# A change to a kernel

A Trainium2 kernel in raw Bass. Each change is traced through the code before it is run; then its result is given, and at the end why.

## The inputs

From the reference program:

~~~python
kernel_name = 'mk_adj_resnorm_d2_adj_r2_da5f37'
~~~

The reference program's inputs, by name, type and shape:

~~~text
x: float32 [6144, 128]
adj: float32 [6144, 6144]
L0_gnn_u: float32 [6144, 2]
L0_gnn_W1: float32 [128, 128]
L0_gnn_b1: float32 [128]
L0_gnn_W2: float32 [128, 128]
L0_gnn_b2: float32 [128]
L0_gnn_Wg: float32 [256, 128]
L0_gnn_bg: float32 [128]
L0_gnn_Wn: float32 [128, 2]
L0_gnn_bn: float32 [2]
L0_gnn_g_in: float32 [128]
L0_gnn_b_in: float32 [128]
L0_gnn_g_out: float32 [128]
L0_gnn_b_out: float32 [128]
L1_gnn_weight: float32 [128, 128]
L1_gnn_bias: float32 [128]
~~~

## The kernel

This version passes the check below. Parts that the changes do not touch are left out, as marked.

~~~python
from contextlib import ExitStack
import concourse.bass as bass
from concourse import mybir
F32 = mybir.dt.float32
F32R = mybir.dt.float32r
BF16 = mybir.dt.bfloat16
ALU = mybir.AluOpType
ACT = mybir.ActivationFunctionType
P = 128
BLK = 4
CW = BLK * P
GW = BLK * CW
HW = GW // 2
RING = 5
SPLITS = 4
AREA = 2 * CW
WHOLE_FIRST = {0: range(12)}
WHOLE_SECOND = ()
ADD_ON_PE = 4
SUBTRACT_ON_DVE = 4
ON_DVE_FROM = 11
LN_EPS = 1e-5
U_EPS = 1e-10
MIN_NORM = 1e-15
MIN_NORM2 = 1e-30
MAX_NORM = 0.996
ATANH_CLIP = 0.9999998807907104
ATANH_MAX_NORM = 3.1063027
SERIES_BELOW2 = 0.0025
def known(c):
    return max(0, c - 1 if c >= CLOSE else c - 2)
def first_layer_row(c, nch):
    both, single = list(range(known(c))), list(range(known(c), nch))
    out = []
    for k in range(nch):
        if (2 * (k + 1) * known(c) + nch) // (2 * nch) > (2 * k * known(c) + nch) // (2 * nch):
            out.append((c, both.pop(0), True, True))
        else:
            out.append((c, single.pop(0), True, False))
    return out
def second_layer(nch):
    a, b = nch - 2, nch - 1
    opening = ([(0, q) for q in range(a)] + [(1, q) for q in range(a)] + [(0, a), (1, a)]
               + [(2, q) for q in range(4)] + [(0, b)] + [(2, q) for q in range(4, 8)] + [(1, b)]
               + [(2, q) for q in range(8, nch)])
    rows, left = [0, 1, 2], list(range(3, nch))
    while left:
        rows.append(left.pop(0))
        if left:
            rows.append(left.pop())
    tiles = opening + [(c, q) for c in rows[3:] for q in range(known(c), nch)]
    return [(c, q, False, True) for c, q in tiles], rows
LATE = 6
STORE_AFTER = 15
RELOAD_AFTER = 4
CLOSE = 12
DVE_FIRST = {"m2m": (5, 0), "part": (4, 2), "gate": (3, 0), "q": (7, 0), "fuse": (9, 5), "stats1": (9, 7),
             "nm1": (10, 9), "resid": (10, 9), "curv0": (14, 3), "affine": (11, 10), "stats2": (13, 10),
             "curv1": (18, 13), "nm2": (14, 12), "curv2": (18, 13), "tc": (20, 15), "k": (20, 19), "beta": (22, 21),
             "xtl": (24, 22)}
ACT_FIRST = {"mx": (2, 0), "tq": (9, 2), "tanh": (9, 5), "y1": (13, 10), "x1": (19, 14), "x1t": (19, 21),
             "ln": (20, 16), "scale": (21, 21), "xth": (24, 23)}
PE_FIRST = {"l0": (2, 0), "tr": (14, 12), "mx": (21, 19)}
DVE_SECOND = {"take": 3, "floor": 7, "norms": 11, "add": 15, "mean": 18}
ACT_SECOND = {"relu": 7, "tanh": 14, "norm": 21}
PE_SECOND = {"turn": 2}
def split_homes(halves, nch):
    n2 = 2 * nch * nch
    pairs = {("ring", i): (0, n2 * 9) for i in range(SPLITS)}
    pairs.update({("early", i): (0, 2 * nch * (6 if i < 2 else 10)) for i in range(4)})
    pairs.update({("late", i): (n2, n2 * 9) for i in range(6)})
    free = {k: a for k, (a, b) in pairs.items()}
    home, wait, last = {}, {}, {}
    for m in halves:
        k = min((k for k in pairs if m < pairs[k][1]), key=lambda k: (free[k], k))
        home[m], wait[m] = k, free[k]
        free[k], last[k] = m + 1, m
    return home, wait, last
def build(nc, x, adjT, u, w1, b1, w2, b2, wg, bg, wn, bn, g_in, b_in, g_out, b_out, w_hyp, b_hyp, out):
    N = x.shape[0] * x.shape[1] // P
    NCH = N // CW
    NB = N // P
    assert NCH == 12
    again, ROWS = second_layer(NCH)
    TILES = [t for c in range(NCH) for t in first_layer_row(c, NCH)] + again
    NT = len(TILES)
    N2 = NCH * NCH
    ORDER = {c: o for o, c in enumerate(ROWS)}
    ENDS = [2 * (1 + max(n for n in range(N2, NT) if TILES[n][0] == c)) for c in ROWS]
    FIRST = {(c, l2): min(n for n, t in enumerate(TILES) if t[0] == c and t[3 if l2 else 2] and (n < N2 or known(c) == 0 or not l2))
             for c in range(NCH) for l2 in (False, True) if not l2 or known(c)}
    PART_ROWS = [c for c in range(NCH) if known(c)]
    LASTBOTH = {c: max(n for n in range(N2) if TILES[n][0] == c and TILES[n][3]) for c in PART_ROWS}
    START2 = {c: min(n for n in range(N2, NT) if TILES[n][0] == c) for c in range(NCH)}
    STOP2 = {c: max(n for n in range(N2, NT) if TILES[n][0] == c) for c in range(NCH)}
    WHOLE = {n for n, (c, q, l1, l2) in enumerate(TILES) if n < N2 and q in WHOLE_FIRST.get(c, ())
             or n >= N2 and q in WHOLE_SECOND}
    HALVES = [m for m in range(2 * NT) if m // 2 not in WHOLE]
    SPLIT_COUNT = {m: i + 1 for i, m in enumerate(HALVES)}
    HOME, FREE, LAST_USE = split_homes(HALVES, NCH)
    with ExitStack() as ctx:
        def sb(name, shape, dt=F32):
            return ctx.enter_context(nc.sbuf_tensor(name, shape, dt))
        A = sb("A", [P, RING, GW])
        AH = sb("AH", [P, SPLITS, HW], F32R)
        AL = sb("AL", [P, SPLITS, HW], F32R)
        FULL = sb("FULL", [P, 3, CW])
        XGH = sb("XGH", [P, N], F32R)
        XGL = sb("XGL", [P, N], F32R)
        XTH = sb("XTH", [P, N], F32R)
        XTL = sb("XTL", [P, N], F32R)
        PART = sb("PART", [P, len(PART_ROWS), CW])
        XR = sb("XR", [P, CW])
        XNT = sb("XNT", [P, CW])
        GB = sb("GB", [P, CW])
        TH = sb("TH", [P, CW])
        FU = sb("FU", [P, CW])
        X1 = sb("X1", [P, CW])
        X1T = sb("X1T", [P, CW])
        HY = sb("HY", [P, CW])
        JUNK = sb("JUNK", [P, 2 * CW], BF16)
        IW = sb("IW", [P, P + 2])
        ident = IW[:, 0:P]
        RX = sb("RX", [P, 2 * P])
        RS = sb("RS", [P, 3 * P])
        RM = sb("RM", [P, P + 1])
        GINC = sb("GINC", [P, 1])
        BINC = sb("BINC", [P, 1])
        GOUT = sb("GOUT", [P, P])
        BOUT = sb("BOUT", [P, P])
        HB = sb("HB", [P, P])
        HBC = sb("HBC", [P, 1])
        BNB = sb("BNB", [P, 2])
        BP = sb("BP", [P, CW], BF16)
        BR = sb("BR", [P, CW], BF16)
        ones = sb("ones", [P, P], BF16)
        NHALF = sb("NHALF", [P, 2 * BLK])
        NEG = sb("NEG", [P, BLK])
        B4 = PART[:, 0, :]
        WH = PART[:, 1, 0:P]
        U = sb("U", [P, NB * 2])
        LG = sb("LG", [P, 2, BLK, 2])
        TOP = sb("TOP", [P, 2, BLK])
        SM = sb("SM", [P, 2, BLK])
        GATE = sb("GATE", [P, NB])
        GATET = sb("GATET", [NB, P])
        BS = sb("BS", [P, BLK, 6])
        MVP = sb("MVP", [P, 3, BLK, 2])
        VP = sb("VP", [P, 3, BLK])
        RSP = sb("RSP", [P, 3, BLK])
        NMP = sb("NMP", [P, 3, BLK])
        MV1 = sb("MV1", [P, BLK, 2])
        MV2 = sb("MV2", [P, BLK, 2])
        MV3 = sb("MV3", [P, 2, BLK, 2])
        small = {n: sb("r_" + n, [P, BLK]) for n in (
            "v1", "rs1", "nm1", "v2", "rs2", "nm2", "sq",
            "m2", "pxy", "m2m", "minv", "t", "q", "th", "tq", "rsc", "x2", "w", "uu", "a", "b", "den", "num", "ax", "bw",
            "bb", "rk", "ra", "alpha", "beta")}
        pair = {n: sb("p_" + n, [P, 2 * BLK]) for n in ("n", "inv", "t", "tc", "ser", "la", "lb", "k")}
        SR = sb("SR", [P, 2, 2 * BLK])
        SINV = sb("SINV", [P, 2, 2 * BLK])
        third = {n: sb("e_" + n, [P, 2, BLK]) for n in ("w", "nr", "t", "th", "rc", "cf", "coef", "v", "rs", "nm")}
        y2 = sb("y2", [P, 1])
        hbs = sb("hbs", [P, 5])
        PS = ctx.enter_context(nc.psum_tensor("PS", [P, 8, CW], F32))
        E = PS[:, 4:8, :]
        xnt_dram = nc.dram_tensor("xnt_scratch", [NCH * P, CW], F32).ap()
        gate_dram = nc.dram_tensor("gate_scratch", [NCH, CW], F32).ap()
        x1_dram = nc.dram_tensor("x1_scratch", [NCH * P, CW], F32).ap()
        S = {}
        for name in (
                "ld0", "ld1", "ld2", "ld3", "ld4", "ld5", "hi", "lo", "used",
                "xin0", "xin1", "xin2", "urow", "norm_vecs", "weights", "vecs", "const", "ident_ready",
                "gum1", "gum2", "gumbel", "pre_v", "pre_rs", "pre_nm", "pre_y", "pre_tr", "pre_xt", "pre_x",
                "gate_arg", "gate_exp", "gates", "xgf", "xgh", "xgl", "gate_tr", "gate_rows", "gate_stored",
                "xnt_stored0", "xnt_stored1", "epi_in",
                "hb_sq", "hb_norm", "hb_tanh", "hb_ready", "y2_ready", "rm_psum", "rm_ready", "wt_scaled", "bias_ready",
                "s1_gated", "l0_mm", "tanh", "v1", "rs1", "nm1", "y1", "v2", "rs2", "nm2", "x1_ready", "x1_stored",
                "x1_tr", "x1t", "mx", "sq1", "m2m", "minv", "q", "tq", "n8", "inv8", "tc", "lns", "alphabeta", "scaled",
                "h", "xth", "xtl", "part_saved",
                "s2_taken", "s2_tr", "coef", "relu", "sq3", "s2max", "s2inv", "n3", "th3", "x1_back", "v3", "rs3", "nm3", "res",
                "res_stored", "dve_link", "pool_link"):
            S[name] = ctx.enter_context(nc.semaphore("s_" + name))
        block = ctx.enter_context(nc.Block())
        class Link:
            def __init__(self, eng, s, nop=False):
                self.eng, self.s, self.nop, self.n = eng, s, nop, 0
            def __call__(self, ins):
                self.n += 1
                ins.then_inc(self.s, 1)
                self.eng.wait_ge(self.s, self.n)
                if self.nop:
                    self.eng.nop(nofuse=True)
        def wait_n(eng, name, value):
            if value > 0:
                eng.wait_ge(S[name], value)
        def b4(ap):
            return ap.rearrange("p (o d) -> p o d", o=1).to_broadcast([P, BLK, P])
        def v4(ap):
            return ap.rearrange("p (b d) -> p b d", b=BLK)
        def blk(t):
            return slice(t * P, (t + 1) * P)
        def xcols(c):
            return slice(c * CW, (c + 1) * CW)
        XIN = (XR, FU, GB)
        YB = (TH, X1)
        XNTB = (XNT, X1T)
        TAKEN = (GB, XNT)
        RELU = (TH, HY)
        RESULT = (XR, X1T, FU, X1)
        def tbank(k):
            return PS[:, 4 + 3 * (k % 2), :]
        def xbanks(k):
            return PS[:, 5:7, :] if k % 2 == 0 else PS[:, 2:4, :]
        def xcell(k, t):
            return xbanks(k)[:, t // 2, (t % 2) * (P + 2):(t % 2) * (P + 2) + P + 2]
        def xlogits(k):
            return xbanks(k)[:, :, 0:2 * (P + 2)].rearrange("p b (i c) -> p b i c", c=P + 2)[:, :, :, P:P + 2]
        def gate_cols(k):
            return slice(k * BLK, (k + 1) * BLK)
        def area(m, ring, first_features, second_features):
            kind, i = HOME[m]
            if kind == "ring":
                return ring[:, i, :]
            at, features = (i + 2, second_features) if kind == "early" else (i, first_features)
            return features[:, at * AREA:(at + 1) * AREA]
        def high(m):
            return area(m, AH, XGH, XTH)
        def low(m):
            return area(m, AL, XGL, XTL)
        def whole(q):
            return FULL[:, q % 3, :]
        def rows_at(c):
            front = c - 1 if 1 <= c <= NCH else None
            back = c - 2 if 2 <= c <= NCH + 1 else None
            return front, back
        def first_places(table):
            out = {}
            for c in range(1, NCH + 2):
                for event, after in table.items():
                    out.setdefault(2 * NCH * c + after[c > LATE], []).append((event, c))
            return out
        def second_places(table):
            out = {}
            for o, end in enumerate(ENDS):
                for event, after in table.items():
                    out.setdefault(end + after, []).append((event, o))
            return out
        def last_place(*tables):
            return max(max(t) for t in tables) + 1
        @block.sync
        def _(sp):
            def load_x(k):
                if k >= 3:
                    sp.wait_ge(S["pre_y"], k - 2)
                sp.dma_start(XIN[k % 3][:, :], x[k * P:(k + 1) * P, :]).then_inc(S[f"xin{k % 3}"], 16)
            def store_xnt(k):
                sp.wait_ge(S["pre_xt"], k + 1)
                sp.dma_start(xnt_dram[k * P:(k + 1) * P, :], XNTB[k % 2][:, :]).then_inc(S[f"xnt_stored{k % 2}"], 16)
            def load_a(n):
                c, q = TILES[n][:2]
                if n >= RING:
                    if n - RING in WHOLE:
                        sp.wait_ge(S["used"], 2 * (n - RING + 1))
                    else:
                        sp.wait_ge(S["lo"], SPLIT_COUNT[2 * (n - RING) + 1])
                row = (c * NCH + q) * P
                sp.dma_start(A[:, n % RING, :], adjT[row:row + P, :]).then_inc(S[f"ld{n % RING}"], 16)
            def load_front(f):
                wait_n(sp, "l0_mm", f)
                wait_n(sp, "v2", f)
                sp.dma_start(GB[:, :], gate_dram[f:f + 1, :].partition_broadcast(P)).then_inc(S["epi_in"], 16)
                sp.dma_start(XNT[:, :], xnt_dram[f * P:(f + 1) * P, :]).then_inc(S["epi_in"], 16)
                sp.dma_start(XR[:, :], x[f * P:(f + 1) * P, :]).then_inc(S["epi_in"], 16)
            def store_x1(f):
                sp.wait_ge(S["x1_ready"], f + 1)
                sp.dma_start(x1_dram[f * P:(f + 1) * P, :], X1[:, :]).then_inc(S["x1_stored"], 16)
            def reload(o):
                c = ROWS[o]
                if o == 0:
                    sp.wait_ge(S["x1_stored"], 16 * NCH)
                    sp.wait_ge(S["v2"], NCH)
                if o == 1:
                    sp.wait_ge(S["mx"], NCH)
                if o == 2:
                    sp.wait_ge(S["x1_ready"], NCH)
                if o == 3:
                    sp.wait_ge(S["x1_tr"], NCH)
                if o >= 4:
                    sp.wait_ge(S["res_stored"], 16 * (o - 3))
                sp.dma_start(RESULT[o % 4][:, :], x1_dram[c * P:(c + 1) * P, :]).then_inc(S["x1_back"], 16)
            def store(o):
                c = ROWS[o]
                sp.wait_ge(S["res"], o + 1)
                sp.dma_start(out[c * P:(c + 1) * P, :], RESULT[o % 4][:, :]).then_inc(S["res_stored"], 16)
            load_x(0)
            for t, v in ((GINC, g_in), (BINC, b_in)):
                sp.dma_start(t[:, :], v.rearrange("(p o) -> p o", o=1)).then_inc(S["norm_vecs"], 16)
            sp.dma_start(U[:, :], u).then_inc(S["urow"], 16)
            sp.dma_start(BNB[:, :], bn.partition_broadcast(P)).then_inc(S["urow"], 16)
            sp.dma_start(IW[:, P:P + 2], wn).then_inc(S["norm_vecs"], 16)
            load_x(1)
            load_x(2)
            load_a(0)
            for t, v in ((HB[:, :], b_hyp), (B4[:, 0:P], b1), (B4[:, P:2 * P], bg), (B4[:, 2 * P:3 * P], b2), (B4[:, 3 * P:], b1),
                         (GOUT[:, :], g_out), (BOUT[:, :], b_out)):
                sp.dma_start(t, v.partition_broadcast(P)).then_inc(S["vecs"], 16)
            sp.dma_start(HBC[:, :], b_hyp.rearrange("(p o) -> p o", o=1)).then_inc(S["vecs"], 16)
            for t, v in ((RX[:, 0:P], w1), (RX[:, P:2 * P], wg[0:P, :]), (RS[:, 0:P], w2),
                         (RS[:, P:2 * P], wg[P:2 * P, :]), (RS[:, 2 * P:3 * P], w2), (WH, w_hyp)):
                sp.dma_start(t, v).then_inc(S["weights"], 16)
            load_a(1)
            load_x(3)
            load_a(2)
            load_x(4)
            load_a(3)
            store_xnt(0)
            store_xnt(1)
            for n in range(4, NCH):
                store_xnt(n - 2)
                if n + 1 < NCH:
                    load_x(n + 1)
                load_a(n)
            for k in range(NCH - 2, NCH):
                store_xnt(k)
                load_a(k + 2)
            load_a(NCH + 2)
            for n in range(NCH + 3, NT):
                c, k = n // NCH, n % NCH
                if n == 16:
                    sp.wait_ge(S["gate_rows"], 1)
                    sp.dma_start(gate_dram.rearrange("c (t p) -> (c t) p", p=P), GATET[:, :]).then_inc(S["gate_stored"], 16)
                if n == 17:
                    sp.wait_ge(S["gate_stored"], 16)
                    sp.wait_ge(S["xnt_stored0"], 16 * (NCH // 2))
                    sp.wait_ge(S["xnt_stored1"], 16 * (NCH // 2))
                    load_front(0)
                if c >= 2 and c <= NCH + 1 and k == 0:
                    store_x1(c - 2)
                if 1 <= c < NCH and k == 10:
                    load_front(c)
                for o, end in enumerate(ENDS):
                    if n == end // 2 + STORE_AFTER:
                        store(o)
                    if n == end // 2 + RELOAD_AFTER:
                        reload(o)
                load_a(n)
            for o, end in enumerate(ENDS):
                if end // 2 + RELOAD_AFTER >= NT:
                    reload(o)
            for o, end in enumerate(ENDS):
                if end // 2 + STORE_AFTER >= NT:
                    store(o)
            sp.wait_ge(S["res_stored"], 16 * NCH)
        @block.gpsimd
        def _(pool):
            g = nc.gpsimd
            r = {k: v[:, :] for k, v in small.items()}
            link = Link(pool, S["pool_link"], nop=True)
            g.memset(ident, 0.0).then_inc(S["ident_ready"], 1)
            g.memset(ones[:, :], 1.0)
            g.memset(NHALF[:, :], -0.5)
            g.memset(NEG[:, :], -1.0)
            g.memset(BP[:, :], 0.0).then_inc(S["const"], 1)
            pool.wait_ge(S["ident_ready"], 1)
            g.affine_select(out=ident, in_=ident, compare_op=ALU.not_equal, fill=1.0, base=0,
                            pattern=[[-1, P]], channel_multiplier=1).then_inc(S["ident_ready"], 1)
            pool.wait_ge(S["const"], 1)
            def rstd_pre(k):
                pool.wait_ge(S["pre_v"], k + 1)
                pool.nop(nofuse=True)
                g.tensor_tensor(RSP[:, k % 3, :], VP[:, k % 3, :], NHALF[:, 0:BLK], ALU.pow).then_inc(S["pre_rs"], 1)
            for k in range(6):
                rstd_pre(k)
            pool.wait_ge(S["hb_sq"], 1)
            pool.nop(nofuse=True)
            link(g.tensor_scalar(hbs[:, 1:2], hbs[:, 0:1], MIN_NORM2, None, ALU.max))
            link(g.tensor_tensor(hbs[:, 2:3], hbs[:, 1:2], NHALF[:, 0:1], ALU.pow))
            g.tensor_tensor(hbs[:, 3:4], hbs[:, 1:2], hbs[:, 2:3], ALU.mult).then_inc(S["hb_norm"], 1)
            for k in range(6, 10):
                rstd_pre(k)
            pool.wait_ge(S["hb_tanh"], 1)
            pool.nop(nofuse=True)
            link(g.tensor_scalar(hbs[:, 4:5], hbs[:, 4:5], MAX_NORM, None, ALU.min))
            link(g.tensor_tensor(hbs[:, 4:5], hbs[:, 4:5], hbs[:, 2:3], ALU.mult))
            link(g.tensor_tensor(HB[:, :], HB[:, :], hbs[:, 4:5].to_broadcast([P, P]), ALU.mult))
            g.tensor_tensor(HBC[:, :], HBC[:, :], hbs[:, 4:5], ALU.mult).then_inc(S["hb_ready"], 1)
            for k in range(10, NCH):
                rstd_pre(k)
            def pow_half(after, count, dst, src, done):
                pool.wait_ge(S[after], count)
                pool.nop(nofuse=True)
                g.tensor_tensor(dst, src, NHALF[:, 0:src.shape[-1]], ALU.pow).then_inc(S[done], 1)
            def first(event, c):
                front, back = rows_at(c)
                if event == "m2m" and back is not None:
                    pow_half("m2m", back + 1, r["minv"], r["m2m"], "minv")
                if event == "stats1" and front is not None:
                    pow_half("v1", front + 1, r["rs1"], r["v1"], "rs1")
                if event == "stats2" and front is not None:
                    pow_half("v2", front + 1, r["rs2"], r["v2"], "rs2")
                if event == "curv2":
                    part = slice(0 if front is not None else BLK, 2 * BLK if back is not None else BLK)
                    pow_half("n8", c, pair["inv"][:, part], pair["n"][:, part], "inv8")
            def second(event, o):
                e = {k: t[:, o % 2, :] for k, t in third.items()}
                sr, sinv = SR[:, o % 2, :], SINV[:, o % 2, :]
                if event == "floor" and o >= ON_DVE_FROM:
                    pow_half("s2max", o + 1 - ON_DVE_FROM, sinv, sr, "s2inv")
                if event == "floor" and o < ON_DVE_FROM:
                    pool.wait_ge(S["sq3"], o + 1)
                    pool.nop(nofuse=True)
                    link(g.tensor_scalar(sr, sr, MIN_NORM2, None, ALU.max))
                    link(g.tensor_tensor(sinv, sr, NHALF[:, :], ALU.pow))
                    link(g.tensor_tensor(e["nr"], sinv[:, BLK:], sr[:, BLK:], ALU.mult))
                    link(g.tensor_scalar(e["w"], sinv[:, 0:BLK], ATANH_MAX_NORM, 1.0, ALU.mult, ALU.min))
                    link(g.tensor_tensor(e["nr"], e["nr"], e["w"], ALU.mult))
                    g.tensor_scalar(e["t"], e["nr"], MIN_NORM, None, ALU.max).then_inc(S["n3"], 1)
                    pool.wait_ge(S["n3"], o + 1)
                    pool.nop(nofuse=True)
                    link(g.tensor_tensor(e["rc"], e["t"], NEG[:, :], ALU.pow))
                    pool.wait_ge(S["th3"], o + 1)
                    pool.nop(nofuse=True)
                    link(g.tensor_scalar(e["cf"], e["th"], MAX_NORM, None, ALU.min))
                    link(g.tensor_tensor(e["cf"], e["cf"], e["rc"], ALU.mult))
                    g.tensor_tensor(e["coef"], e["cf"], e["w"], ALU.mult).then_inc(S["coef"], 1)
                if event == "add":
                    pow_half("v3", o + 1, e["rs"], e["v"], "rs3")
            events, results = first_places(DVE_FIRST), second_places(DVE_SECOND)
            for m in range(last_place(events, results)):
                for event, c in events.get(m, []):
                    first(event, c)
                for event, o in results.get(m, []):
                    second(event, o)
        @block.scalar
        def _(act):
            a = nc.scalar
            r = {k: v[:, :] for k, v in small.items()}
            act.wait_ge(S["gum1"], 1)
            a.activation(U[:, :], U[:, :], ACT.Ln).then_inc(S["gum2"], 1)
            act.wait_ge(S["gum1"], 2)
            a.activation(U[:, :], U[:, :], ACT.Ln).then_inc(S["gum2"], 1)
            def normalize(k):
                act.wait_ge(S["pre_nm"], k + 1)
                wait_n(act, "pre_tr", k - 1)
                for t in range(BLK):
                    last = a.activation(YB[k % 2][:, blk(t)], XIN[k % 3][:, blk(t)], ACT.Identity,
                                        bias=NMP[:, k % 3, t:t + 1], scale=RSP[:, k % 3, t:t + 1])
                last.then_inc(S["pre_y"], 1)
            def transposed(k):
                if k == 0:
                    act.wait_ge(S["norm_vecs"], 48)
                act.wait_ge(S["pre_tr"], k + 1)
                wait_n(act, "pre_x", k - 1)
                wait_n(act, f"xnt_stored{k % 2}", 16 * (k // 2))
                a.activation(XNTB[k % 2][:, :], tbank(k), ACT.Identity, bias=BINC[:, 0:1],
                             scale=GINC[:, 0:1]).then_inc(S["pre_xt"], 1)
            def gate_exp(k):
                act.wait_ge(S["gate_arg"], k + 1)
                a.activation(LG[:, k % 2, :, :], LG[:, k % 2, :, :], ACT.Exp).then_inc(S["gate_exp"], 1)
            def gated(k):
                act.wait_ge(S["gates"], k + 1)
                wait_n(act, "used", 2 * (k - 2))
                wait_n(act, "xgl", k - 2)
                for t in range(BLK):
                    last = a.activation(whole(k)[:, blk(t)], xcell(k, t)[:, 0:P], ACT.Copy,
                                        scale=GATE[:, k * BLK + t:k * BLK + t + 1])
                last.then_inc(S["xgf"], 1)
            def gated_high(k):
                act.wait_ge(S["xgf"], k + 1)
                a.activation(XGH[:, xcols(k)], whole(k), ACT.Copy).then_inc(S["xgh"], 1)
            def split_high(m):
                n, h = m // 2, m % 2
                if n in WHOLE:
                    return
                if h == 0:
                    act.wait_ge(S[f"ld{n % RING}"], 16 * (n // RING + 1))
                wait_n(act, "used", FREE[m])
                a.activation(high(m), A[:, n % RING, h * HW:(h + 1) * HW], ACT.Copy).then_inc(S["hi"], 1)
            def hyp_setup(k):
                if k == 1:
                    act.wait_ge(S["vecs"], 128)
                    a.activation(JUNK[:, 0:P], HB[:, :], ACT.Square, accum_out=hbs[:, 0:1]).then_inc(S["hb_sq"], 1)
                if k == 4:
                    act.wait_ge(S["hb_norm"], 1)
                    a.activation(hbs[:, 4:5], hbs[:, 3:4], ACT.Tanh).then_inc(S["hb_tanh"], 1)
                if k == 7:
                    act.wait_ge(S["hb_ready"], 1)
                    a.activation(JUNK[:, 0:P], HB[:, :], ACT.Square, accum_out=y2[:, 0:1]).then_inc(S["y2_ready"], 1)
            normalize(0)
            normalize(1)
            transposed(0)
            normalize(2)
            gate_exp(0)
            transposed(1)
            gated(0)
            gate_exp(1)
            for k in range(NCH):
                if k + 2 < NCH:
                    transposed(k + 2)
                if k + 1 < NCH:
                    gated(k + 1)
                if k + 3 < NCH:
                    normalize(k + 3)
                gated_high(k)
                if k + 2 < NCH:
                    gate_exp(k + 2)
                hyp_setup(k)
            act.wait_ge(S["gate_tr"], 1)
            a.activation(GATET[:, :], PS[0:NB, 7, 0:P], ACT.Copy).then_inc(S["gate_rows"], 1)
            def first(event, c):
                front, back = rows_at(c)
                if event == "mx" and back is not None:
                    act.wait_ge(S["mx"], back + 1)
                    wait_n(act, "xtl", back)
                    a.activation(v4(HY[:, :]), E[:, :, 0:P], ACT.Copy)
                    for t in range(BLK):
                        a.activation(JUNK[:, blk(t)], E[:, t, 0:P], ACT.Square, accum_out=small["m2"][:, t:t + 1])
                    a.activation(r["pxy"], E[:, :, P], ACT.Copy).then_inc(S["sq1"], 1)
                if event == "tq" and back is not None:
                    act.wait_ge(S["q"], back + 1)
                    a.activation(r["th"], r["q"], ACT.Tanh).then_inc(S["tq"], 1)
                if event == "tanh" and front is not None:
                    act.wait_ge(S["l0_mm"], front + 1)
                    a.activation(v4(TH[:, :]), E[:, :, P:2 * P], ACT.Tanh, scale=0.5).then_inc(S["tanh"], 1)
                if event == "y1" and front is not None:
                    act.wait_ge(S["nm1"], front + 1)
                    for t in range(BLK):
                        last = a.activation(FU[:, blk(t)], FU[:, blk(t)], ACT.Identity, bias=small["nm1"][:, t:t + 1],
                                            scale=small["rs1"][:, t:t + 1])
                    last.then_inc(S["y1"], 1)
                if event == "x1" and front is not None:
                    act.wait_ge(S["nm2"], front + 1)
                    wait_n(act, "x1_stored", 16 * front)
                    for t in range(BLK):
                        last = a.activation(X1[:, blk(t)], FU[:, blk(t)], ACT.Identity, bias=small["nm2"][:, t:t + 1],
                                            scale=small["rs2"][:, t:t + 1])
                    last.then_inc(S["x1_ready"], 1)
                if event == "x1t" and front is not None:
                    act.wait_ge(S["x1_tr"], front + 1)
                    a.activation(X1T[:, :], E[:, 0, :], ACT.Copy).then_inc(S["x1t"], 1)
                if event == "ln":
                    part = slice(0 if front is not None else BLK, 2 * BLK if back is not None else BLK)
                    act.wait_ge(S["tc"], c)
                    a.activation(pair["la"][:, part], pair["tc"][:, part], ACT.Ln, bias=1.0, scale=1.0)
                    a.activation(pair["lb"][:, part], pair["tc"][:, part], ACT.Ln, bias=1.0, scale=-1.0).then_inc(S["lns"], 1)
                if event == "scale" and back is not None:
                    act.wait_ge(S["alphabeta"], back + 1)
                    for t in range(BLK):
                        a.activation(HY[:, blk(t)], HY[:, blk(t)], ACT.Copy,
                                     scale=small["alpha"][:, t:t + 1]).then_inc(S["scaled"], 1)
                if event == "xth" and back is not None and back not in WHOLE_SECOND:
                    act.wait_ge(S["h"], back + 1)
                    act.wait_ge(S["used"], 2 * NCH * back)
                    a.activation(XTH[:, xcols(back)], HY[:, :], ACT.Copy).then_inc(S["xth"], 1)
            def result(event, o):
                i = o % 2
                if event == "relu":
                    act.wait_ge(S["s2_tr"], o + 1)
                    if o == 1:
                        act.wait_ge(S["h"], NCH)
                    wait_n(act, "v3", o - 1)
                    a.activation(RELU[i][:, :], E[:, i, :], ACT.Relu).then_inc(S["relu"], 1)
                    for t in range(BLK):
                        a.activation(JUNK[:, blk(t)], E[:, i, blk(t)], ACT.Square, accum_out=SR[:, i, t:t + 1])
                    act.wait_ge(S["relu"], o + 1)
                    for t in range(BLK):
                        last = a.activation(JUNK[:, blk(BLK + t)], RELU[i][:, blk(t)], ACT.Square, accum_out=SR[:, i, BLK + t:BLK + t + 1])
                    last.then_inc(S["sq3"], 1)
                if event == "tanh":
                    act.wait_ge(S["n3"], o + 1)
                    a.activation(third["th"][:, i, :], third["t"][:, i, :], ACT.Tanh).then_inc(S["th3"], 1)
                if event == "norm":
                    act.wait_ge(S["nm3"], o + 1)
                    for t in range(BLK):
                        last = a.activation(RESULT[o % 4][:, blk(t)], RESULT[o % 4][:, blk(t)], ACT.Identity,
                                            bias=third["nm"][:, i, t:t + 1], scale=third["rs"][:, i, t:t + 1])
                    last.then_inc(S["res"], 1)
            act.wait_ge(S["rm_psum"], 1)
            a.activation(RM[:, :], PS[:, 4, 0:P + 1], ACT.Copy).then_inc(S["rm_ready"], 1)
            events, results = first_places(ACT_FIRST), second_places(ACT_SECOND)
            for m in range(2 * NCH, max(2 * NT, last_place(events, results))):
                if m < 2 * NT:
                    split_high(m)
                for event, c in events.get(m, []):
                    first(event, c)
                for event, o in results.get(m, []):
                    result(event, o)
        @block.vector
        def _(dve):
            v = nc.vector
            r = {k: t[:, :] for k, t in small.items()}
            link = Link(dve, S["dve_link"])
            dve.wait_ge(S["urow"], 32)
            v.tensor_scalar(U[:, :], U[:, :], U_EPS, 1.0, ALU.max, ALU.min).then_inc(S["gum1"], 1)
            def stats(src, mv, var, done):
                for t in range(BLK):
                    last = v.bn_stats(BS[:, t, :], src[:, blk(t)])
                link(last)
                dve.nop(nofuse=True)
                for t in range(BLK):
                    last = v.bn_aggr(mv[:, t, :], BS[:, t, :])
                link(last)
                v.tensor_scalar(var, mv[:, :, 1], LN_EPS, None, ALU.add).then_inc(S[done], 1)
            def neg_mean(mv, rs, nm, done):
                v.scalar_tensor_tensor(out=nm, in0=mv[:, :, 0], scalar=-1.0, in1=rs, op0=ALU.mult,
                                       op1=ALU.mult).then_inc(S[done], 1)
            def stats_pre(k):
                dve.wait_ge(S[f"xin{k % 3}"], 16 * (k // 3 + 1))
                wait_n(dve, "pre_rs", k - 2)
                stats(XIN[k % 3], MVP[:, k % 3, :, :], VP[:, k % 3, :], "pre_v")
            def neg_mean_pre(k):
                dve.wait_ge(S["pre_rs"], k + 1)
                wait_n(dve, "pre_y", k - 2)
                neg_mean(MVP[:, k % 3, :, :], RSP[:, k % 3, :], NMP[:, k % 3, :], "pre_nm")
            def gate_begin(k):
                lg, top = LG[:, k % 2, :, :], TOP[:, k % 2, :]
                dve.wait_ge(S["pre_x"], k + 1)
                link(v.tensor_tensor(lg.rearrange("p (b i) c -> p b i c", b=2), xlogits(k),
                                     U[:, k * 2 * BLK:(k + 1) * 2 * BLK].rearrange("p (b i c) -> p b i c", b=2, c=2), ALU.add))
                link(v.tensor_tensor(top, lg[:, :, 0], lg[:, :, 1], ALU.max))
                v.tensor_tensor(lg, lg, top.rearrange("p (b o) -> p b o", o=1).to_broadcast([P, BLK, 2]),
                                ALU.subtract).then_inc(S["gate_arg"], 1)
            def gate_end(k):
                lg, top, sm, gate = LG[:, k % 2, :, :], TOP[:, k % 2, :], SM[:, k % 2, :], GATE[:, gate_cols(k)]
                dve.wait_ge(S["gate_exp"], k + 1)
                link(v.tensor_tensor(sm, lg[:, :, 0], lg[:, :, 1], ALU.add))
                link(v.reciprocal(sm, sm))
                link(v.tensor_tensor(lg, lg, sm.rearrange("p (b o) -> p b o", o=1).to_broadcast([P, BLK, 2]), ALU.mult))
                link(v.tensor_tensor(top, lg[:, :, 1], lg[:, :, 0], ALU.is_gt))
                link(v.tensor_tensor(top, top, lg[:, :, 1], ALU.add))
                v.tensor_tensor(gate, top, lg[:, :, 1], ALU.subtract).then_inc(S["gates"], 1)
            def gated_low(k):
                dve.wait_ge(S["xgh"], k + 1)
                v.tensor_tensor(XGL[:, xcols(k)], whole(k), XGH[:, xcols(k)].bitcast(F32),
                                ALU.subtract).then_inc(S["xgl"], 1)
            def split_low(m):
                n, h = m // 2, m % 2
                if n in WHOLE:
                    return
                dve.wait_ge(S["hi"], SPLIT_COUNT[m])
                v.tensor_tensor(low(m), A[:, n % RING, h * HW:(h + 1) * HW], high(m).bitcast(F32),
                                ALU.subtract).then_inc(S["lo"], 1)
            def prepare():
                dve.wait_ge(S["weights"], 16 * 6)
                v.tensor_scalar(RX[:, 0:P], RX[:, 0:P], 0.5, None, ALU.mult)
                v.tensor_scalar(RS[:, 0:P], RS[:, 0:P], -0.5, None, ALU.mult).then_inc(S["wt_scaled"], 1)
                dve.wait_ge(S["vecs"], 128)
                dve.wait_ge(S["const"], 1)
                link(v.tensor_tensor(B4[:, 0:P], B4[:, 0:P], B4[:, 2 * P:3 * P], ALU.subtract))
                v.tensor_scalar(B4[:, 0:P], B4[:, 0:P], 0.5, None, ALU.mult)
                link(v.tensor_scalar(B4[:, 3 * P:], B4[:, 3 * P:], 0.5, None, ALU.mult))
                for row in (0, 32):
                    v.tensor_copy(BP[row:row + 1, :], B4[row:row + 1, :])
                    link(v.tensor_copy(BR[:, :], B4[:, :]))
                    link(v.tensor_tensor(B4[:, :], B4[:, :], BR[:, :], ALU.subtract))
                v.tensor_copy(BP[64:65, :], B4[64:65, :]).then_inc(S["bias_ready"], 1)
            stats_pre(0)
            dve.wait_ge(S["gum2"], 1)
            v.tensor_scalar(U[:, :], U[:, :], -1.0, U_EPS, ALU.mult, ALU.add).then_inc(S["gum1"], 1)
            stats_pre(1)
            neg_mean_pre(0)
            dve.wait_ge(S["gum2"], 2)
            v.scalar_tensor_tensor(out=U[:, :].rearrange("p (b k) -> p b k", k=2),
                                   in0=U[:, :].rearrange("p (b k) -> p b k", k=2), scalar=-1.0,
                                   in1=BNB[:, :].rearrange("p (o k) -> p o k", o=1).to_broadcast([P, NB, 2]),
                                   op0=ALU.mult, op1=ALU.add).then_inc(S["gumbel"], 1)
            stats_pre(2)
            neg_mean_pre(1)
            dve.wait_ge(S["gumbel"], 1)
            gate_begin(0)
            neg_mean_pre(2)
            gate_end(0)
            stats_pre(3)
# ... lines 675 to 713 left out
            def first(event, c):
# ... lines 715 to 732 left out
                if event == "fuse" and front is not None:
                    dve.wait_ge(S["tanh"], front + 1)
                    link(v.scalar_tensor_tensor(out=v4(FU[:, :]), in0=v4(TH[:, :]), scalar=1.0, in1=E[:, :, 0:P],
                                                op0=ALU.add, op1=ALU.mult))
# ... lines 737 to 806 left out
            def result(event, o):
                i, c = o % 2, ROWS[o]
                e = {k: t[:, i, :] for k, t in third.items()}
                if event == "take":
                    dve.wait_ge(S["used"], ENDS[o])
                    wait_n(dve, "s2_tr", o - 1)
                    acc = PS[:, o % 4, :]
# ... lines 814 to 826 left out
                if event == "add":
# ... lines 828 to 836 left out
                    for t in range(BLK):
                        last = v.scalar_tensor_tensor(out=RESULT[o % 4][:, blk(t)], in0=RELU[i][:, blk(t)],
                                                      scalar=e["coef"][:, t:t + 1], in1=RESULT[o % 4][:, blk(t)],
                                                      op0=ALU.mult, op1=ALU.add)
                    link(last)
                    stats(RESULT[o % 4], MV3[:, i, :, :], e["v"], "v3")
                if event == "mean":
                    dve.wait_ge(S["rs3"], o + 1)
                    wait_n(dve, "res", o - 1)
                    neg_mean(MV3[:, i, :, :], e["rs"], e["nm"], "nm3")
            events, results = first_places(DVE_FIRST), second_places(DVE_SECOND)
            for m in range(2 * NCH, max(2 * NT, last_place(events, results))):
                if m < 2 * NT:
                    split_low(m)
                for event, c in events.get(m, []):
# ... lines 852 to 855 left out
        def _(pe):
# ... lines 857 to 859 left out
            def transposes(k):
                pe.wait_ge(S["pre_y"], k + 1)
                wait_n(pe, "pre_xt", k - 1)
                for t in range(BLK):
                    last = p.transpose(tbank(k)[:, blk(t)], YB[k % 2][:, blk(t)], ident)
                last.then_inc(S["pre_tr"], 1)
            def rows_and_logits(k):
                pe.wait_ge(S["pre_xt"], k + 1)
                wait_n(pe, "xgf", k - 1)
                for t in range(BLK):
                    last = p.matmul(xcell(k, t), XNTB[k % 2][:, blk(t)], IW[:, :], start=True, stop=True)
                last.then_inc(S["pre_x"], 1)
            def product(acc, hi, lo, q, t, m, start, stop):
                st = slice(q * CW + t * P, q * CW + (t + 1) * P)
                if m // 2 in WHOLE:
                    return p.matmul(acc, whole(q)[:, blk(t)], A[:, m // 2 % RING, t * CW:(t + 1) * CW], start=start, stop=stop)
                mv = slice((t % 2) * CW, (t % 2 + 1) * CW)
                p.matmul(acc, hi[:, st], high(m)[:, mv], start=start, stop=False)
                p.matmul(acc, hi[:, st], low(m)[:, mv], start=False, stop=False)
                return p.matmul(acc, lo[:, st], high(m)[:, mv], start=False, stop=stop)
# ... lines 880 to 974 left out
            def turn(o):
                i = o % 2
                pe.wait_ge(S["s2_taken"], o + 1)
                if o < 2:
                    pe.wait_ge(S["sq1"], NCH)
                else:
                    pe.wait_ge(S["sq3"], o - 1)
                for t in range(BLK):
                    last = p.transpose(E[:, i, blk(t)], TAKEN[i][:, blk(t)], ident)
                last.then_inc(S["s2_tr"], 1)
            events, results = first_places(PE_FIRST), second_places(PE_SECOND)
            for m in range(2 * NCH, max(2 * NT, last_place(events, results))):
                if m < 2 * NT:
                    half(m)
                for event, c in events.get(m, []):
# ... lines 990 to 992 left out
_INS = ["x", "adjT", "u", "w1", "b1", "w2", "b2", "wg", "bg", "wn", "bn", "g_in", "b_in", "g_out", "b_out",
        "w_hyp", "b_hyp"]
def kernel(**inputs):
# ... lines 996 to 1012 left out
    for name in _INS:
        a = np.ascontiguousarray(host[name])
        arrays[f"in_{name}_dram"] = a
        args.append(nc.dram_tensor(f"in_{name}_dram", a.shape, mybir.dt.from_np(a.dtype), kind="ExternalInput").ap())
    args.append(nc.dram_tensor("out_0_dram", (nch * P, CW), F32, kind="ExternalOutput").ap())
# ... lines 1018 to 1022 left out
~~~

## The check

Each version is built for the chip and then run in the instruction-level simulator with its race detector on. The run must end, and the outputs must be finite and agree with the reference within bounds. A version can fail by a data race, a semaphore race, a deadlock, NaN or inf, wrong values, a read of memory that it has not written, or a refusal by the build. The simulator fills memory that was never written with NaN and refuses most reads of bytes that still belong to an earlier tile.

## Change 1, to the kernel above

~~~diff
--- before.py
+++ after.py
@@ -51,7 +51,6 @@
     tiles = opening + [(c, q) for c in rows[3:] for q in range(known(c), nch)]
     return [(c, q, False, True) for c, q in tiles], rows
 LATE = 6
-STORE_AFTER = 15
 RELOAD_AFTER = 4
 CLOSE = 12
 DVE_FIRST = {"m2m": (5, 0), "part": (4, 2), "gate": (3, 0), "q": (7, 0), "fuse": (9, 5), "stats1": (9, 7),
@@ -62,7 +61,7 @@
              "ln": (20, 16), "scale": (21, 21), "xth": (24, 23)}
 PE_FIRST = {"l0": (2, 0), "tr": (14, 12), "mx": (21, 19)}
 DVE_SECOND = {"take": 3, "floor": 7, "norms": 11, "add": 15, "mean": 18}
-ACT_SECOND = {"relu": 7, "tanh": 14, "norm": 21}
+ACT_SECOND = {"relu": 7, "tanh": 14, "norm": 21, "store": 22}
 PE_SECOND = {"turn": 2}
 def split_homes(halves, nch):
     n2 = 2 * nch * nch
@@ -289,10 +288,6 @@
                 if o >= 4:
                     sp.wait_ge(S["res_stored"], 16 * (o - 3))
                 sp.dma_start(RESULT[o % 4][:, :], x1_dram[c * P:(c + 1) * P, :]).then_inc(S["x1_back"], 16)
-            def store(o):
-                c = ROWS[o]
-                sp.wait_ge(S["res"], o + 1)
-                sp.dma_start(out[c * P:(c + 1) * P, :], RESULT[o % 4][:, :]).then_inc(S["res_stored"], 16)
             load_x(0)
             for t, v in ((GINC, g_in), (BINC, b_in)):
                 sp.dma_start(t[:, :], v.rearrange("(p o) -> p o", o=1)).then_inc(S["norm_vecs"], 16)
@@ -340,17 +335,12 @@
                 if 1 <= c < NCH and k == 10:
                     load_front(c)
                 for o, end in enumerate(ENDS):
-                    if n == end // 2 + STORE_AFTER:
-                        store(o)
                     if n == end // 2 + RELOAD_AFTER:
                         reload(o)
                 load_a(n)
             for o, end in enumerate(ENDS):
                 if end // 2 + RELOAD_AFTER >= NT:
                     reload(o)
-            for o, end in enumerate(ENDS):
-                if end // 2 + STORE_AFTER >= NT:
-                    store(o)
             sp.wait_ge(S["res_stored"], 16 * NCH)
         @block.gpsimd
         def _(pool):
@@ -576,6 +566,10 @@
                         last = a.activation(RESULT[o % 4][:, blk(t)], RESULT[o % 4][:, blk(t)], ACT.Identity,
                                             bias=third["nm"][:, i, t:t + 1], scale=third["rs"][:, i, t:t + 1])
                     last.then_inc(S["res"], 1)
+                if event == "store":
+                    c = ROWS[o]
+                    act.wait_ge(S["res"], o + 1)
+                    act.dma_start(out[c * P:(c + 1) * P, :], RESULT[o % 4][:, :]).then_inc(S["res_stored"], 16)
             act.wait_ge(S["rm_psum"], 1)
             a.activation(RM[:, :], PS[:, 4, 0:P + 1], ACT.Copy).then_inc(S["rm_ready"], 1)
             events, results = first_places(ACT_FIRST), second_places(ACT_SECOND)
~~~

### Trace

1. The diff, hunk by hunk.
- Hunk 1 removes `STORE_AFTER = 15`.
- Hunk 2 adds `"store": 22` to `ACT_SECOND`, one place after `"norm": 21`.
- Hunk 3 removes `store(o)` from the sync block, with its wait `S["res"] >= o + 1` and its DMA `RESULT[o % 4]` to `out`, which increments `res_stored` by 16.
- Hunks 4 and 5 remove the `store(o)` calls in the tile loop and in the tail. `reload(o)` and the final `res_stored >= 16 * NCH` wait stay.
- Hunk 6 adds the same wait and DMA to the scalar block's `result`.

2. The numbers. NCH = 12, N2 = 144. `known(c)` is 0 for c = 0, 1, 2 and c - 2 for c = 3..11.
- The opening has 10 + 10 + 2 + 4 + 1 + 4 + 1 + 4 = 36 tiles, n = 144..179. Row 0 ends at n = 170, row 1 at 175, row 2 at 179.
- ROWS = [0, 1, 2, 3, 11, 4, 10, 5, 9, 6, 8, 7]. Row c >= 3 has 14 - c tiles: 11, 3, 10, 4, 9, 5, 8, 6, 7, 63 in all. NT = 243.
- ENDS = 342, 352, 360, 382, 388, 408, 416, 434, 444, 460, 472, 486.
- Stores sit at ACT place ENDS[o] + 22: 364, 374, 382, 404, 410, 430, 438, 456, 466, 482, 494, 508.
- Reloads sit at n = ENDS[o]/2 + 4: 175, 180, 184, 195, 198, 208, 212, 221, 226, 234, 240, and 247 in the tail.

3. Are all twelve stores issued? The ACT loop runs to `max(2 * NT, last_place(events, results))`, and `last_place` is now 509, so place 508 is reached. `STORE_AFTER` has no remaining use in the printed lines. `res_stored` ends at 192, which matches the final wait.

4. Is the instruction legal? The Trainium skill, "DMA: Bandwidth & Descriptors", states that ACT issues plain HWDGE DMAs as SP does. The copy is fp32 SBUF to fp32 DRAM with no cast, and the increment is 16.

5. Does the store read finished data? `norm` attaches `res` to the last of four activations, and `act.wait_ge(S["res"], o + 1)` precedes the DMA. This is the same increment and value that the removed SP store used. Each `out` block is written once.

6. Can SP and ACT block each other? `reload(o)` for o >= 4 waits for `res_stored >= 16 * (o - 3)`, meaning stores 0..o-4. ACT place m runs `split_high(m)`, which needs `load_a(m // 2)`, and SP issues that load after any reload at the same n.
- reload(4) at n = 198 needs store 0 at place 364, tile 182, already loaded.
- reload(6) at 212 needs store 2 at place 382, tile 191.
- reload(7) at 221 needs store 3, tile 202.
- reload(10) at 240 needs store 6, tile 219.
- reload(11) in the tail needs store 7, tile 228.

In the other direction, store o needs `norm` o, which needs `add` o and so reload(o). reload(0) at n = 175 comes before the load of tile 182 in SP order. No cycle forms.

7. Which SP waits go with `store`? Only `res >= o + 1`. The old stores sat at n = ENDS[o]/2 + 15: 186, 191, 195, 206, 209, 219, 223, 232, 237, then the tail. That wait told SP that `norm` o was done, and through `nm3` and DVE order that `add` o was done. The question is whether anything issued later on SP relied on it.

8. Candidate: `res_stored` with several stores in flight. reload(4) waits for 16. SP reaches n = 198 after `load_a(197)`, which waits for `lo` of tile 192, ACT place 385. By then stores 0, 1 and 2 (places 364, 374, 382) have been issued, and ACT never waits on `res_stored`. In the old order, stores 0, 1 and 2 (186, 191, 195) also came before reload(4) at 198 with no wait between them. The race on this wait is therefore not new in count. The same skill page warns that a shared DMA semaphore can be filled by a later transfer's early completions. The passing check shows that the detector accepted this wait with the stores and the waiter on one queue. Now the increments come from ACT and the wait is on SP. Store 3 (place 404) cannot be issued before reload(4)'s wait only if tile 202 is loaded after it. `load_a(202)` does follow n = 198 on SP, so that ordering holds. For reload(5) at 208 (value 32): store 4 at place 410 needs tile 205, loaded before 208, so stores 0..4 may be in flight. The old order had stores 0..3 before 208. In both versions the stores come from one queue in the order o.

9. Candidate: `x1_back`, incremented by each reload. Its consumer, the wait in DVE `add`, is in left-out lines 828 to 836 and is not guessed at. Are consecutive reloads still separated by a consumer wait? `add` o sits at DVE place ENDS[o] + 15. `load_a(n)` waits for `lo` of tile n - 5, so before reload at n, SP knows DVE place 2(n - 6) + 1.
- reload(1) at 180 knows place 349, while add 0 is at 357. They are unordered, and the old order had no store before 186 either.
- reload(4) at 198 knows 385, which covers add 2 (375). The old `res >= 3` gave the same.
- reload(5) at 208 knows 405, which covers add 4 (403). The old `res >= 4` gave add 3.
- reload(6) at 212 knows 413, add 4. The old order gave add 4.
- reload(7) at 221 knows 431, add 6 (431 follows the split, so add 5). The old order gave add 5.
- reload(10) at 240 knows 469, add 8 (459). The old order gave add 8.
- reload(11) knows the wait of `load_a(242)`, place 475's split, so add 9 is not covered. The old order also gave add 8, because the tail stores followed it.

Nothing is lost with the removed waits.

10. Overwrite of `RESULT[o % 4]`. reload(o) writes the slot that store o - 4 reads, and `res_stored >= 16 * (o - 3)` guards it, unchanged. The final wait of 192 is met only by all twelve stores.

11. Neighbours on ACT. The store follows `split_high(m)` and the `norm` one place earlier. At place 382 no other ACT event shares data with it. The added wait is on ACT's own earlier increment, so it always clears.

12. Weighing. No new deadlock, illegal operand or unwritten read appears, and the knowledge SP lost is recovered through the `lo` waits. The riskiest access is reload(o) overwriting a slot that the ACT-issued store reads, closed by `sp.wait_ge(S["res_stored"], 16 * (o - 3))`. The residual risk is that this wait, now across queues with several stores in flight, is flagged as a semaphore race. The stores still come in order from a single queue, so the forecast is a pass.

Verdict before the run: it passes the check (chance of passing: 72 in 100).

### Result

The version failed with a semaphore race.

~~~text
SemaphoreRace: SP (I-604) waits for semaphore $193 s_res_stored >= 16, which can be met by Activation (I-2883) (incremented it to 16) and also by Activation (I-2958) (incremented it to 48): on hardware the wait may pass after either.
~~~

## Trying a fix

The message sets SP's wait in `reload(4)`, `res_stored >= 16`, against two ACT increments: I-2883, to 16, is store 0, and I-2958, to 48, is store 2. Stores 0, 1 and 2 are issued at places 364, 374 and 382; `load_a(197)` waits for `lo` at place 385, so all three may be in flight before n = 198. Store 2 follows neither the wait nor store 0's completion. Step 8 met this wait but trusted queue order, which does not order completions. Hunk 6 moved the DMA to ACT; formerly loads queued behind store 0 on SP likely supplied the order. The repair needs a count that no other slot's store can fill: one semaphore per `RESULT` slot. Making ACT wait for each store would also order them, but would hold up its splits.

~~~diff
--- before.py
+++ after.py
@@ -179,5 +179,5 @@
                 "h", "xth", "xtl", "part_saved",
                 "s2_taken", "s2_tr", "coef", "relu", "sq3", "s2max", "s2inv", "n3", "th3", "x1_back", "v3", "rs3", "nm3", "res",
-                "res_stored", "dve_link", "pool_link"):
+                "res_stored0", "res_stored1", "res_stored2", "res_stored3", "dve_link", "pool_link"):
             S[name] = ctx.enter_context(nc.semaphore("s_" + name))
         block = ctx.enter_context(nc.Block())
@@ -287,5 +287,5 @@
                     sp.wait_ge(S["x1_tr"], NCH)
                 if o >= 4:
-                    sp.wait_ge(S["res_stored"], 16 * (o - 3))
+                    sp.wait_ge(S[f"res_stored{o % 4}"], 16 * (o // 4))
                 sp.dma_start(RESULT[o % 4][:, :], x1_dram[c * P:(c + 1) * P, :]).then_inc(S["x1_back"], 16)
             load_x(0)
@@ -342,5 +342,6 @@
                 if end // 2 + RELOAD_AFTER >= NT:
                     reload(o)
-            sp.wait_ge(S["res_stored"], 16 * NCH)
+            for i in range(4):
+                sp.wait_ge(S[f"res_stored{i}"], 16 * (NCH // 4))
         @block.gpsimd
         def _(pool):
@@ -570,5 +571,5 @@
                     c = ROWS[o]
                     act.wait_ge(S["res"], o + 1)
-                    act.dma_start(out[c * P:(c + 1) * P, :], RESULT[o % 4][:, :]).then_inc(S["res_stored"], 16)
+                    act.dma_start(out[c * P:(c + 1) * P, :], RESULT[o % 4][:, :]).then_inc(S[f"res_stored{o % 4}"], 16)
             act.wait_ge(S["rm_psum"], 1)
             a.activation(RM[:, :], PS[:, 4, 0:P + 1], ACT.Copy).then_inc(S["rm_ready"], 1)
~~~

For o >= 4, `reload(o)` counts exactly the earlier stores of its slot. The next increment there is store o, which follows `norm` and `add` of o and, through the likely `x1_back` wait in left-out lines, this reload. Each slot ends at 48, so the final waits cover all twelve stores. Three more semaphores bring the printed list's last from $195 to $198, below 256. The remaining risk is a hidden race on `x1_back`, whose old ordering step 9 found kept. Chance of passing: 86 in 100.

The patched version passed the check.

The run confirms that one semaphore per `RESULT` slot clears the reported race and that no other fault shows; the patched version was not run on a chip. It does not prove the `x1_back` link, a labelled guess at left-out lines, nor any one hunk alone. The "Hunk 6" of the try is hunk 5: the printed diff of change 1 has five hunks. The patch cures the fault: each reload counts only its own slot's stores. It gives up three more semaphores, and the stores stay on ACT.

## Why change 1 failed

The Trainium skill, "DMA: Bandwidth & Descriptors", gives the rule: one semaphore per in-flight slot. Before the change, `load_a(186)` followed store 0 on SP's queue, and `load_a(191)` waits through `lo` for that load. Ring order and the strongly ordered semaphore write likely proved store 0 complete (not run).

A chip is exposed too: `reload(4)` could overwrite `XR` while a slow engine still reads it (not run).

The trace in hindsight. Step 8 reached the reported wait with correct numbers and cited the right warning. It then set the warning aside: "The race on this wait is therefore not new in count." It assumed the old wait was merely tolerated, without asking what ordered it. Its words "with no wait between them" are false: `load_a(191)`, after store 1 and before store 2, waits for `lo`. The printed sync loop shows `load_a(n)` after every `store(o)` of the tile loop at the same n, on the same queue, and the `lo` wait five tiles later. Every old store that a reload needs sat more than five tiles before that reload.

Step 7 weighed only the removed wait and missed that the store's place on SP's queue went too.

Step 10's "guards it, unchanged" is false once several stores in flight, with nothing else to order them before SP's wait, feed one count. Step 12's "still come in order from a single queue" took issue order for completion order. Its claim that the overwrite is "closed by" the `res_stored` wait repeats step 10's error, and the `lo` waits it relies on recover what SP knew of `add`, not the completion of the stores.

Step 9's "add 6" for `reload(7)` should read add 5, as its parenthesis says. Step 1 miscounts the hunks: hunk 4 removes the calls in both the tile loop and the tail, and hunk 5 adds the DMA to the scalar block. The trace named no second fault, and the patched version showed none.

To carry over. When several transfers in flight share a semaphore, check for each partial-count wait what proves the intended transfer complete, and check it again when a DMA moves to another issuing queue. A later, waited-for DMA on the old queue may have supplied that proof, and it does not move along.
